# A change to a kernel

A Trainium2 kernel in raw Bass. Each change is traced through the code before it is run; then its result is given, and at the end why.

## The inputs

From the reference program:

~~~python
kernel_name = 'mk_early_fusion_d2_tok_img768_r4_1d703c'
~~~

The reference program's inputs, by name, type and shape:

~~~text
x: float32 [32, 3, 128, 128]
txt: float32 [32, 32, 192]
L0_tok_weight: float32 [192, 3, 16, 16]
L0_tok_move_bias: float32 [3]
L0_attn_Wq: float32 [192, 192]
L0_attn_bq: float32 [192]
L0_attn_Wk: float32 [192, 192]
L0_attn_bk: float32 [192]
L0_attn_Wv: float32 [192, 192]
L0_attn_bv: float32 [192]
L0_attn_Wo: float32 [192, 192]
L0_attn_bo: float32 [192]
L0_ffn_slots: float32 [64, 192]
L0_ffn_scale: float32 [64]
L0_ffn_fc1_weight: float32 [64, 192, 768]
L0_ffn_fc1_bias: float32 [64, 768]
L0_ffn_fc2_weight: float32 [64, 768, 192]
L0_ffn_fc2_bias: float32 [64, 192]
L0_ffn_norm_weight: float32 [192]
L1_attn_Wq: float32 [192, 192]
L1_attn_Wk: float32 [192, 192]
L1_attn_Wv: float32 [192, 192]
L1_ffn_Wr: float32 [192, 8]
L1_ffn_W1: float32 [8, 192, 768]
L1_ffn_b1: float32 [8, 768]
L1_ffn_W2: float32 [8, 768, 192]
L1_ffn_b2: float32 [8, 192]
~~~

## The kernel

This version passes the check below. Parts that the changes do not touch are left out, as marked.

~~~python
from contextlib import ExitStack
import itertools
import numpy as np
import concourse.bass as bass
from concourse import mybir
F32 = mybir.dt.float32
BF16 = mybir.dt.bfloat16
F32R = mybir.dt.float32r
ALU = mybir.AluOpType
ACT = mybir.ActivationFunctionType
AX = mybir.AxisListType
B = 32
# ... lines 13 to 92 left out
def build(nc, A):
    with ExitStack() as ctx:
# ... lines 95 to 99 left out
        g.ident = sb("ident", [128, 128])
# ... lines 101 to 120 left out
        g.ps = psum
# ... lines 122 to 217 left out
def embed(nc, A, g):
# ... lines 219 to 224 left out
    with ExitStack() as ctx:
# ... lines 226 to 244 left out
        def _(sp):
# ... lines 246 to 255 left out
            sp.dma_start(g.ident[:, :], A["ident"]).then_inc(g.s_const, 16)
# ... lines 257 to 320 left out
def attention0(nc, A, g):
    with ExitStack() as ctx:
# ... lines 323 to 467 left out
        def _(pe):
            pe.wait_ge(g.s_const, 16)
            pe.wait_ge(s_sl, 4)
            for k in range(2):
                mm = pe.transpose(slT_ps[:, k, :], sl[:, k * HALF:(k + 1) * HALF], g.ident[0:NS, 0:NS])
# ... lines 473 to 476 left out
            def transpose_x(b, i):
# ... lines 478 to 480 left out
                for hf in range(2):
                    mm = pe.transpose(bank_x[0:HALF, hf * T:(hf + 1) * T], xn[:, i % 2, hf * HALF:(hf + 1) * HALF],
                                      g.ident[0:T, 0:T])
# ... lines 484 to 514 left out
            def turn(b, i, r):
                for j in range(HG):
                    mm = pe.transpose(bank_pT[r][:, j * T:(j + 1) * T], p[:, i % 2, r * HG + j, :], g.ident[0:T, 0:T])
# ... lines 518 to 556 left out
def keep_clock(pe, g, n, cols=N_CLOCK):
    pe.wait_ge(g.s_ring[0], 16)
    for _ in range(n):
        pe.matmul(g.ps[:, 3, 0:cols], g.ident[:, :], g.ring[0][:, 0:cols], start=True, stop=True)
def dispatch(nc, A, g):
# ... lines 562 to 564 left out
    with ExitStack() as ctx:
# ... lines 566 to 716 left out
        def _(pe):
            def transpose_x(q, i):
                item(pe, s_u, q, 2)
                reused(pe, s_xTs, q, 2)
                for b in range(2):
                    for k in range(2):
                        mm = pe.transpose(b_x[i % 2][:, b, k, :], u[:, q * 2 + b, k * HALF:(k + 1) * HALF],
                                          g.ident[0:T, 0:T])
# ... lines 725 to 731 left out
            def transpose_logits(q, i):
                item(pe, s_lg, q)
                reused(pe, s_dsub, q, 1)
                for b in range(CH):
                    mm = pe.transpose(b_lgT[:, b, :], lg[:, q * CH + b, :],
                                      g.ident[0:T, 0:T])
                mm.then_inc(s_lgT, 1)
            def transpose_weights(q, i):
                item(pe, s_d, q)
                reused(pe, s_dTs, q, 1)
                for b in range(CH):
                    mm = pe.transpose(b_dT[:, b, :], dm[:, i, b, :], g.ident[0:NS, 0:NS])
# ... lines 744 to 746 left out
                for b in range(CH):
                    for r in range(2):
                        mm = pe.matmul(b_cT[64 * r:64 * r + 64, b, :], lg[:, q * CH + b, :], g.ident[0:T, 0:T],
# ... lines 750 to 767 left out
def slot_ffn(nc, A, g):
    with ExitStack() as ctx:
# ... lines 770 to 879 left out
        def _(pe):
# ... lines 881 to 898 left out
            def turn(gr):
                pe.wait_ge(s_hid_a, 2 * gr + 2)
                pe.wait_ge(s_hid_v, 2 * gr + 2)
                for q in range(3):
                    if gr >= 1:
                        pe.wait_ge(s_hb, 3 * (gr - 1) + q + 1)
                    for m in range(4):
                        r, k = (4 * q + m) // FC, (4 * q + m) % FC
                        mm = pe.transpose(b_hT[q][:, 128 * m:128 * (m + 1)], hid[:, r, 128 * k:128 * (k + 1)], g.ident[:, :])
# ... lines 908 to 952 left out
def attention1(nc, A, g):
    with ExitStack() as ctx:
# ... lines 955 to 1119 left out
        def _(pe):
            def transpose_x(b, i):
                item(pe, s_xn, b)
                reused(pe, s_xTs, b, 1)
                for k in range(2):
                    mm = pe.transpose(b_x[:, k, :], xn[:, i % 2, k * HALF:(k + 1) * HALF], g.ident[0:T, 0:T])
                mm.then_inc(s_xTp, 1)
            def transpose_qk(b, i):
                item(pe, s_rot, b)
                reused(pe, s_rTs, b, 1)
                for m in range(4):
                    mm = pe.transpose(b_rT[:, m, :], ra[:, i % 2, m * HALF:(m + 1) * HALF], g.ident[0:T, 0:T])
                mm.then_inc(s_rTp, 1)
            def transpose_p(b, i):
                item(pe, s_exp, b)
                reused(pe, s_pTs, b, 1)
                pe.transpose(b_pT, p[:, i % 2, :], g.ident[0:T, 0:T]).then_inc(s_pTp, 1)
# ... lines 1137 to 1160 left out
            def turn_h(b, i):
# ... lines 1162 to 1164 left out
                for k in range(2):
                    mm = pe.transpose(b_hT[:, k, :], hn[:, i, k * HALF:(k + 1) * HALF], g.ident[0:T, 0:T])
# ... lines 1167 to 1181 left out
def route(nc, A, g):
    with ExitStack() as ctx:
# ... lines 1184 to 1187 left out
        iota, padrow, before, tokid = g.iota, g.padrow, g.before, g.tokid
# ... lines 1189 to 1191 left out
        both = sb("both", [T, B, NE])
# ... lines 1193 to 1290 left out
                src = g.lg if k == 0 else lg2
                link(v.tensor_reduce(m[:, k, :], src[:, :, :], AX.X, ALU.max))
                link(v.tensor_tensor(key[:, :, :], src[:, :, :], wide(m[:, k, :], NE), ALU.is_equal))
                link(v.scalar_tensor_tensor(key[:, :, :], key[:, :, :], -float(NE), experts, ALU.mult, ALU.add))
                if k == 1:
                    v.wait_ge(s_gates, 1)
                link(v.tensor_reduce(place[:, 0, :], key[:, :, :], AX.X, ALU.min))
                link(v.tensor_tensor(oh[:, k, :, :], key[:, :, :], wide(place[:, 0, :], NE), ALU.is_equal))
                if k == 0:
                    v.tensor_scalar(gates[:, :, 2], place[:, 0, :], float(NE), None, ALU.add).then_inc(s_gates, 1)
                    link(v.scalar_tensor_tensor(lg2[:, :, :], oh[:, 0, :, :], -1e30, g.lg[:, :, :], ALU.mult, ALU.add))
            v.tensor_tensor(ex[:, :], m[:, 1, :], m[:, 0, :], ALU.subtract).then_inc(s_d, 1)
            v.tensor_tensor(both[:, :, :], oh[:, 0, :, :], oh[:, 1, :, :], ALU.add).then_inc(s_both, 1)
            v.wait_ge(s_ex, 1)
            link(v.tensor_scalar(c[:, 1, :], ex[:, :], 1.0, None, ALU.add))
            link(v.reciprocal(c[:, 0, :], c[:, 1, :]))
            link(v.tensor_tensor(c[:, 1, :], ex[:, :], c[:, 0, :], ALU.mult))
            v.tensor_copy(gates[:, :, 0], c[:, 1, :]).then_inc(s_gates, 1)
            v.tensor_tensor(gates[:, :, 1], c[:, 0, :], c[:, 1, :], ALU.subtract).then_inc(s_gates, 1)
            v.wait_ge(s_pre, 1)
            link(v.tensor_copy(cnt[:, :, :], b_cnt))
            link(v.tensor_tensor_scan(cum[:, :, :].rearrange("p e b -> p (e b)"), ones[:, :],
                                      cnt[:, :, :].rearrange("p e b -> p (e b)"), 0.0, ALU.mult, ALU.add))
            upto_, n_, tiles, ctiles, shift = (e8[:, i, :] for i in range(5))
            start = e8[:, 5, :]
            link(v.tensor_copy(upto_, cum[:, :, B - 1]))
            link(v.memset(start, 0.0))
            link(v.tensor_copy(e8[:, 5, 1:NE], e8[:, 0, 0:NE - 1]))
            link(v.tensor_tensor(n_, upto_, start, ALU.subtract))
            link(v.tensor_scalar(tiles, n_, 1.0 / 128, 127.0 / 128 - 0.5 + 1.0 / 256, ALU.mult, ALU.add))
            link(v.tensor_scalar(tiles, tiles, MAGIC, None, ALU.add))
            link(v.tensor_scalar(tiles, tiles, -MAGIC, None, ALU.add))
            link(v.tensor_tensor_scan(ctiles, ones[:, 0:NE], tiles, 0.0, ALU.mult, ALU.add))
            link(v.tensor_tensor(shift, ctiles, tiles, ALU.subtract))
            link(v.scalar_tensor_tensor(shift, shift, 128.0, start, ALU.mult, ALU.subtract))
            link(v.tensor_tensor(pos, pos, cnt[0:T, :, :], ALU.subtract))
            link(v.tensor_tensor(pos, b_intra, pos, ALU.add))
            link(v.tensor_tensor(pos, pos, wide(shift[0:T, :], B), ALU.add))
            for k in range(2):
                link(v.tensor_tensor(key[:, :, :], pos.rearrange("p e b -> p b e"), oh[:, k, :, :], ALU.mult))
                link(v.tensor_reduce(place[:, k, :], key[:, :, :], AX.X, ALU.add))
            link(v.tensor_scalar(tile[:, :, :], place[:, :, :], 1.0 / 128, -0.5 + 1.0 / 256, ALU.mult, ALU.add))
            link(v.tensor_scalar(tile[:, :, :], tile[:, :, :], MAGIC, None, ALU.add))
            link(v.tensor_scalar(tile[:, :, :], tile[:, :, :], -MAGIC, None, ALU.add))
            link(v.scalar_tensor_tensor(row[:, :, :], tile[:, :, :], -128.0, place[:, :, :], ALU.mult, ALU.add))
            link(v.tensor_copy(tile_b[:, :, :], tile[:, :, :]))
            v.wait_ge(s_many, 2)
            def along(x, n):
                return x.unsqueeze(1).broadcast_to([T, n, PART])
            for q in range(NP):
                i, k = q % 2, q * PART // B
                cols = slice(PART * q % B, PART * q % B + PART)
                if q >= 2:
                    v.wait_ge(s_part, q - 1)
                v.tensor_tensor(occ[:, i, :, :], many[:, 0:NTILES, :], along(tile_b[:, k, cols], NTILES),
                                ALU.is_equal).then_inc(s_occ, 1)
                v.tensor_tensor(ohp[:, i, :, :], many[:, :, :], along(row[:, k, cols], 128), ALU.is_equal).then_inc(s_ohp, 1)
                v.wait_ge(s_occ, q + 1)
                v.tensor_scalar(info[:, i, 0, :, :], occ[:, i, :, :], tokid[:, 0:1], None, ALU.mult).then_inc(s_ohp, 1)
                v.tensor_tensor(info[:, i, 1, :, :], occ[:, i, :, :], along(number[:, cols], NTILES), ALU.mult).then_inc(s_ohp, 1)
            link(v.tensor_tensor(tge[:, :, :], wide(iota[:, 0:NTILES], NE),
                                 ctiles.unsqueeze(1).broadcast_to([128, NTILES, NE]), ALU.is_ge))
            link(v.tensor_reduce(g.tef[:, :], tge[:, :, :], AX.X, ALU.add))
            link(v.tensor_scalar(g.tef[:, :], g.tef[:, :], float(NE - 1), None, ALU.min))
            link(v.tensor_copy(g.te[:, :], g.tef[:, :]))
            v.wait_ge(s_list, 1)
            link(v.tensor_copy(lst[:, 0, :], b_list[:, 0, :]))
            link(v.tensor_scalar(lst[:, 1, :], lst[:, 0, :], 1.0, None, ALU.min))
            link(v.scalar_tensor_tensor(lst[:, 2, :], b_list[:, 1, :], float(T), lst[:, 0, :], ALU.mult, ALU.add))
            link(v.scalar_tensor_tensor(lst[:, 2, :], lst[:, 1, :], padrow[:, 1:2], lst[:, 2, :], ALU.mult, ALU.add))
            link(v.tensor_scalar(g.idx[:, :], lst[:, 2, :], padrow[:, 0:1], None, ALU.add))
        @block.tensor
        def _(pe):
            pe.wait_ge(s_both, 1)
            flat = both[:, :, :].rearrange("p b e -> p e b")
            pe.matmul(b_intra, before[:, :], flat, start=True, stop=True)
            pe.matmul(b_cnt, ones[0:T, 0:128], flat, start=True, stop=True).then_inc(s_pre, 1)
            for q in range(NP):
                pe.wait_ge(s_ohp, (NCH + 1) * (q + 1))
                for j in range(PART):
# ... lines 1371 to 1376 stand in the diff
            return g.phase_sem("x_" + name)
        def sb(name, shape, dt=F32):
            return ctx.enter_context(nc.sbuf_tensor("x_" + name, shape, dt))
        N2 = F // 2
        xg = sb("xg", [128, NX, DX])
        one = sb("one", [128, 128])
        x_hi = sb("x_hi", [128, 2, 128], F32R)
        x_lo = sb("x_lo", [128, 2, 128], F32R)
        hid = sb("hid", [128, F])
        h_hi = sb("h_hi", [128, FC, 128], F32R)
        h_lo = sb("h_lo", [128, FC, 128], F32R)
        b2 = sb("b2", [128, NE, D])
        ys = sb("ys", [128, 2, D])
        mine = sb("mine", [128, UNROLL])
        cw = sb("cw", [128, UNROLL])
        s_mine, s_cw = sem("mine"), sem("cw")
        (s_b2, s_mem, s_one, s_lo_v, s_sum, s_xTp, s_xh, s_xl, s_h1, s_r0, s_r1, s_hTp, s_hh, s_hl, s_y, s_ya, s_ys) = (
            sem(n) for n in ("b2", "mem", "one", "lo_v", "sum", "xTp", "xh", "xl", "h1", "r0", "r1", "hTp", "hh", "hl", "y", "ya",
                             "ys"))
        s_x, s_add = g.s_x, g.s_add
        b_x = g.ps[:, 0, 0:256].rearrange("p (k t) -> p k t", k=2)
        b_h = [g.ps[:, 1 + n, 0:N2] for n in range(2)]
        b_hT = [g.ps[:, 3 + n, 0:3 * 128].rearrange("p (k t) -> p k t", k=3) for n in range(2)]
        b_y = [g.ps[:, 5 + i, 0:2 * D].rearrange("p (two d) -> p two d", two=2) for i in range(2)]
        n_early = len(g.pieces)
        on_pool = [n for n in range(len(g.late_pieces)) if n % 2 == 1]
        on_vector = [n for n in range(len(g.late_pieces)) if n % 2 == 0]
        block = ctx.enter_context(nc.Block())
        @block.sync
        def _(sp):
# ... lines 1407 to 1416 stand in the diff
                        pool.wait_ge(s_xTp, t - NX + 1)
                        pool.wait_ge(s_cw, t - NX + 1)
                    pool.indirect_dma_start(out=xg[:, t % NX, :], out_offset=None, in_=A["xtab"][:, :],
                                            in_offset=bass.IndirectOffsetOnAxis(ap=g.idx[:, t:t + 1], axis=0)
                                            ).then_inc(s_x[t % NX], 16)
                if t == NX - 1:
                    for n in on_pool:
                        pool.wait_ge(g.s_hi, n_early + n + 1)
                        _, full, hi, lo = g.late_pieces[n]
                        pool.tensor_tensor(lo, full, hi.bitcast(F32), ALU.subtract).then_inc(g.s_lo, 1)
                i = t - 4
                if i >= 0:
                    pool.wait_ge(s_ys, i + 1)
                    if i >= 1:
                        pool.wait_ge(s_add, 16 * i)
                    pool.indirect_dma_start(out=A["out"][:, :],
                                            out_offset=bass.IndirectOffsetOnAxis(ap=g.idx[:, i:i + 1], axis=0),
                                            in_=ys[:, i % 2, :], in_offset=None, compute_op=ALU.add).then_inc(s_add, 16)
            pool.wait_ge(s_add, 16 * NTILES)
        @block.scalar
        def _(act):
            def x_copy(i, u):
                item(act, s_xTp, i)
                reused(act, s_h1, i, 1, 2)
                act.activation(x_hi[:, :, :], b_x, ACT.Copy).then_inc(s_xh, 1)
            def relu(i, u):
                reused(act, s_hTp, i, 1, 2)
                act.wait_ge(s_h1, i * 2 + 1)
                act.activation(hid[:, 0:N2], b_h[0], ACT.Relu).then_inc(s_r0, 1)
            def turn_copy(i, u):
                reused(act, s_y, i, 1)
                for n in range(2):
                    act.wait_ge(s_hTp, i * 2 + n + 1)
                    act.activation(h_hi[:, 3 * n:3 * n + 3, :], b_hT[n], ACT.Copy).then_inc(s_hh, 1)
            def weigh(i, u):
                item(act, s_ya, i)
                item(act, s_cw, i)
                act.activation(ys[:, u % 2, :], ys[:, u % 2, :], ACT.Copy, scale=cw[:, u:u + 1]).then_inc(s_ys, 1)
# ... lines 1455 to 1460 stand in the diff
                v.tensor_tensor(lo, full, hi.bitcast(F32), ALU.subtract).then_inc(s_lo_v, 1)
            v.wait_ge(s_b2, 16)
            def x_rest(i, u):
                item(v, s_xh, i)
                v.tensor_tensor(x_lo[:, 0, :], b_x[:, 0, :], x_hi[:, 0, :].bitcast(F32), ALU.subtract)
                v.tensor_tensor(x_lo[0:64, 1, :], b_x[0:64, 1, :], x_hi[0:64, 1, :].bitcast(F32),
                                ALU.subtract).then_inc(s_xl, 1)
            def gate(i, u):
                item(v, s_xh, i)
                v.tensor_tensor(mine[:, u:u + 1], xg[:, u, DK + 2:DK + 3], g.tef[:, bass.ds(i, 1)], ALU.is_equal).then_inc(s_mine, 1)
                item(v, s_mine, i)
                reused(v, s_ys, i, UNROLL)
                v.scalar_tensor_tensor(cw[:, u:u + 1], xg[:, u, DK + 1:DK + 2], mine[:, u:u + 1], xg[:, u, DK:DK + 1],
                                       ALU.mult, ALU.add).then_inc(s_cw, 1)
            def relu(i, u):
                reused(v, s_hTp, i, 1, 2)
                v.wait_ge(s_h1, i * 2 + 2)
                v.tensor_scalar(hid[:, N2:F], b_h[1], 0.0, None, ALU.max).then_inc(s_r1, 1)
            def turn_rest(i, u):
                for n in range(2):
                    v.wait_ge(s_hh, i * 2 + n + 1)
                    v.tensor_tensor(h_lo[:, 3 * n:3 * n + 3, :], b_hT[n], h_hi[:, 3 * n:3 * n + 3, :].bitcast(F32),
                                    ALU.subtract).then_inc(s_hl, 1)
            def add_bias(i, u):
                e = v.value_load(g.te[0:1, bass.ds(i, 1)], min_val=0, max_val=NE - 1)
                item(v, s_y, i)
                if not isinstance(i, int) or i >= 2:
                    v.wait_ge(s_add, i * 16 - 16)
                v.tensor_tensor(ys[:, u % 2, :].unsqueeze(1), b_y[u % 2][:, 0, :].unsqueeze(1), b2[:, bass.ds(e, 1), :],
                                ALU.add).then_inc(s_sum, 1)
                item(v, s_sum, i)
                v.tensor_tensor(ys[:, u % 2, :], b_y[u % 2][:, 1, :], ys[:, u % 2, :], ALU.add).then_inc(s_ya, 1)
# ... lines 1493 to 1498 stand in the diff
            regs = [pe.alloc_register(f"tile_expert{u}") for u in range(UNROLL)]
            def pick(i, u):
                pe.reg_load(regs[u], g.te[0:1, bass.ds(i, 1)])
            def expert(u):
                return pe.snap(regs[u], min_val=0, max_val=NE - 1)
            def weights(w, rows, e, cols):
                return w[0:rows, bass.ds(e, 1), cols].rearrange("p a f -> p (a f)")
            def transpose_x(i, u):
                if isinstance(i, int):
                    pe.wait_ge(s_x[u], 16 * (i // NX + 1))
                else:
                    pe.wait_ge(s_x[u], (i - u) * (16 // NX) + 16)
                reused(pe, s_xl, i, 1)
                for k in range(2):
                    mm = pe.transpose(b_x[:, k, :], xg[:, u, k * 128:(k + 1) * 128], g.ident[:, :])
                mm.then_inc(s_xTp, 1)
            def first(i, u):
                e = expert(u)
                item(pe, s_xl, i)
                terms = ((x_hi, 0, g.w_lo["a"], 128), (x_hi, 0, g.w_hi["a"], 128), (x_lo, 0, g.w_hi["a"], 128),
                         (x_hi, 1, g.w_lo["b"], 128), (x_lo, 1, g.w_hi["b"], 66))
                for n in range(2):
                    for m, (x, k, w, rows) in enumerate(terms):
                        mm = pe.matmul(b_h[n], x[0:rows, k, :], weights(w, rows, e, slice(n * N2, (n + 1) * N2)),
                                       start=(m == 0), stop=(m == len(terms) - 1))
                    mm.then_inc(s_h1, 1)
            def turn(i, u):
                item(pe, s_r0, i)
                item(pe, s_r1, i)
                reused(pe, s_hl, i, 1, 2)
                for n in range(2):
                    for k in range(3):
                        c = 3 * n + k
                        mm = pe.transpose(b_hT[n][:, k, :], hid[:, c * 128:(c + 1) * 128], g.ident[:, :])
                    mm.then_inc(s_hTp, 1)
            def second(i, u):
                if isinstance(i, int) and i == 0:
                    pe.wait_ge(g.s_lo, n_early + len(on_pool))
                    pe.wait_ge(s_lo_v, len(on_vector))
                e = expert(u)
                reused(pe, s_ya, i, 2)
                for k in range(FC):
                    pe.wait_ge(s_hl, i * 2 + k // 3 + 1)
                    pe.matmul(b_y[u % 2], h_hi[:, k, :], g.w_pairs[:, :, k, bass.ds(e, 1), :].rearrange("p two a d -> p two (a d)"),
                              start=(k == 0), stop=False)
                    mm = pe.matmul(b_y[u % 2][:, 1, :], h_lo[:, k, :], g.w_pairs[:, 1, k, bass.ds(e, 1), :].rearrange(
                        "p a d -> p (a d)"), start=False, stop=(k == FC - 1))
                mm.then_inc(s_y, 1)
            steps(pe, NTILES, [(pick, 0), (transpose_x, 0), (second, 2), (turn, 1), (first, 0)])
def lay_out(i):
    a = {k: np.asarray(v) for k, v in i.items()}
    x = a["x"]
    xs = np.zeros_like(x)
    xs[:, :, 1:, 1:] = x[:, :, :-1, :-1]
    n = 128 // PATCH
    xs = xs.reshape(B, CIN, n, PATCH, n, PATCH).transpose(3, 5, 1, 0, 2, 4).reshape(KC, 128, B * n * n)
    w = a["L0_tok_weight"].transpose(2, 3, 1, 0).reshape(KP, D)
    kw = (np.arange(KP) // CIN) % PATCH
    q = {
        "x_patches": xs,
        "txt": a["txt"],
        "tok_w": w,
        "tok_move": np.tile(a["L0_tok_move_bias"], KP // CIN).reshape(KC, 128).T,
        "tok_keep": (kw != 0).astype(np.float32).reshape(KC, 128).T,
        "ident": np.eye(128, dtype=np.float32),
        "head_mask": np.kron(np.ones((HH // 2, 1)), np.kron(np.eye(2), np.ones((DH, 1)))).astype(np.float32),
        "a0_wqk": np.concatenate([np.concatenate([a["L0_attn_Wq"], a["L0_attn_Wk"]], 1),
                                  np.concatenate([a["L0_attn_bq"], a["L0_attn_bk"]])[None]], 0),
        "a0_wv": np.concatenate([a["L0_attn_Wv"], a["L0_attn_bv"][None]], 0),
        "a0_bo": a["L0_attn_bo"],
    }
    by_place = np.arange(NS).reshape(2, NGR, SC).transpose(0, 2, 1).reshape(NS)
    q.update({"norm_w": a["L0_ffn_norm_weight"], "slots": a["L0_ffn_slots"][by_place],
              "slot_scale": a["L0_ffn_scale"][by_place], "fc2_b": a["L0_ffn_fc2_bias"][by_place]})
    w1 = a["L0_ffn_fc1_weight"].reshape(2, NGR, 2, 2, KQ, 64, F)
    q["slot_w1"] = w1.transpose(1, 2, 0, 5, 3, 4, 6).reshape(2 * NGR, 128, UNIT)
    w2 = a["L0_ffn_fc2_weight"].reshape(2, NGR, SC, FC, 128, D)
    q["slot_w2"] = w2.transpose(1, 0, 4, 2, 3, 5).reshape(2 * NGR, 128, UNIT)
    q["slot_b1"] = a["L0_ffn_fc1_bias"].reshape(2, NGR, SC, FC, 128).transpose(4, 1, 0, 3, 2).reshape(128, NS * FC)
    theta = np.float32(10000.0) ** (-2.0 * np.arange(D // 2, dtype=np.float32) / np.float32(D))
# ... lines 1579 to 1616 left out
~~~

## The check

Each version is built for the chip and then run in the instruction-level simulator with its race detector on. The run must end, and the outputs must be finite and agree with the reference within bounds. A version can fail by a data race, a semaphore race, a deadlock, NaN or inf, wrong values, a read of memory that it has not written, or a refusal by the build. The simulator fills memory that was never written with NaN and refuses most reads of bytes that still belong to an earlier tile.

## Change 1, to the kernel above

~~~diff
--- before.py
+++ after.py
@@ -1371,6 +1371,8 @@
                     mm = pe.matmul(b_list, ohp[:, q % 2, :, j], info[:, q % 2, :, :, j], start=(q == 0 and j == 0),
                                    stop=(q == NP - 1 and j == PART - 1))
                 mm.then_inc(s_list if q == NP - 1 else s_part, 1)
+            for _ in range(34):
+                pe.transpose(g.ps[:, 7, 0:128], g.ident[:, :], g.ident[:, :])
 def expert_tiles(nc, A, g):
     with ExitStack() as ctx:
         def sem(name):
@@ -1407,10 +1409,6 @@
             sp.dma_start(b2[:, :, :], A["moe_b2"].unsqueeze(0).broadcast_to([128, NE, D])).then_inc(s_b2, 16)
         @block.gpsimd
         def _(pool):
-            pool.memset(one[:, :], 1.0).then_inc(s_mem, 1)
-            pool.wait_ge(s_mem, 1)
-            pool.tensor_copy(x_lo[64:128, 1, :], one[64:128, :]).then_inc(s_one, 1)
-            pool.wait_ge(s_one, 1)
             for t in range(NTILES + 4):
                 if t < NTILES:
                     if t >= NX:
@@ -1455,6 +1453,9 @@
             steps(act, NTILES, [(relu, 1), (x_copy, 0), (turn_copy, 1), (weigh, 2)])
         @block.vector
         def _(v):
+            v.memset(one[:, :], 1.0).then_inc(s_mem, 1)
+            v.wait_ge(s_mem, 1)
+            v.tensor_copy(x_lo[64:128, 1, :], one[64:128, :]).then_inc(s_one, 1)
             for n in on_vector:
                 v.wait_ge(g.s_hi, n_early + n + 1)
                 _, full, hi, lo = g.late_pieces[n]
@@ -1493,6 +1494,8 @@
             steps(v, NTILES, [(relu, 1), (x_rest, 0), (turn_rest, 1), (add_bias, 2), (gate, 0)])
         @block.tensor
         def _(pe):
+            for _ in range(12):
+                pe.transpose(g.ps[:, 7, 0:128], g.ident[:, :], g.ident[:, :])
             pe.wait_ge(s_one, 1)
             pe.wait_ge(g.s_lo, n_early)
             pe.wait_ge(g.s_b1r, 32)
~~~

### Trace

1. Hunks in order.
   - Hunk 1 appends 34 fp32 PE transposes at the end of `route`'s tensor program. They read `g.ident` and write `g.ps[:, 7, 0:128]`, with no wait and no increment.
   - Hunk 2 removes Pool's memset of `one`, its copy to `x_lo[64:128, 1, :]`, and the increments and waits on `s_mem` and `s_one`.
   - Hunk 3 puts that memset and copy at the head of the vector program, with one wait on `s_mem`.
   - Hunk 4 puts 12 of the same transposes before PE's `pe.wait_ge(s_one, 1)`.

2. Operands of the transpose. `g.ident` is `sb("ident", [128, 128])` with no dtype given, and elsewhere `pe.transpose(..., hid[...], g.ident[:, :])` uses it with fp32 data. Input, identity and output are all 128x128. The output is 512 bytes inside one 2 KiB bank. The allocation of `g.ps` is left out; the Trainium skill's PSUM page gives eight banks, so index 7 is a real bank, and printed views reach bank 6.

3. Who fills `g.ident` before the new reads? The DMA in `embed` carries `.then_inc(g.s_const, 16)`, and PE in `attention0` runs `pe.wait_ge(g.s_const, 16)`. Both new sites come later on PE. No printed line writes `g.ident` again.

4. Can the transposes collide with each other? 34 writes hit the same bytes from one engine, in one row tile. The Trainium skill's TensorE page has matmuls start and complete in program order, so PE against PE is ordered. The 12 in `expert_tiles` follow the 34 on the same queue.

5. Bank 7 inside `expert_tiles`: `b_x` is bank 0, `b_h` is 1 and 2, `b_hT` is 3 and 4, `b_y` is 5 and 6. All PSUM views of the phase are printed and none is 7. A transpose clears has_written bits only in its own bank, so the `b_y` accumulations in 5 and 6 keep theirs.

6. Bank 7 inside `route`. After the last q, `mm.then_inc(s_list ...)` fires and the transposes start at once, while vector wakes on `v.wait_ge(s_list, 1)` and reads `b_list[:, 0, :]` and `b_list[:, 1, :]`. If `b_list` lay in bank 7, this would be a race and overwritten data. `b_intra` and `b_cnt` are read earlier: vector copies `b_cnt` and adds `b_intra` before it produces `occ` and `ohp`, and PE waits `s_ohp` up to `(NCH + 1) * NP` before its last matmuls. Those two are thus finished even if they were in bank 7. The banks of `b_list` and of any other view are assigned in lines left out, so this place stays open; no printed line puts a view in 7.

7. The removed Pool block. Its waits were `s_mem >= 1` and `s_one >= 1`, both on Pool itself. Nothing Pool does next reads `one` or `x_lo`: at t=0 it gathers into `xg[:, 0, :]`, and at t=NX-1 it subtracts into `lo` after `g.s_hi`. Its loop gates `s_xTp`, `s_cw`, `s_ys`, `s_add` keep their counts.

8. The vector block. The memset writes `one`, increments `s_mem` to 1, vector waits for 1, then the copy reads `one[64:128, :]`. That wait covers the same-engine read after write. The copy has one SBUF input and starts at partition 64 on both sides. Its F32R output is a type vector already writes in `x_rest`. Increment totals remain 1 for `s_mem` and 1 for `s_one`, each with a single incrementing engine.

9. Does the copy overlap later vector writes? `x_rest` writes `x_lo[:, 0, :]` and `x_lo[0:64, 1, :]`; the copy owns partitions 64 to 127 of slot 1. They are disjoint. The reader is `(x_lo, 1, g.w_hi["b"], 66)`, rows 0 to 65, so rows 64 and 65 need the ones. PE passes `pe.wait_ge(s_one, 1)` before `first`, at tile 0, a middle tile and the last alike, since nobody rewrites those rows.

10. Could the new order deadlock? PE waits on `s_one`, and vector raises it before any wait except `s_mem`, so it comes even before the `g.s_hi` wait. The 12 transposes wait on nothing. No cycle is made.

11. Do `one` and `x_lo` reuse `route`'s bytes? Vector's last `route` work follows `s_list`, after PE's reads of `ohp` and `info`. Pool wrote the same tensors at the phase start before, and sync starts `b2` there unguarded; the phase boundary itself is in unprinted code. Vector's own start comes after the wait in its last `link(...)` of `route`, which narrows what is left to Pool, ScalarE and DMA work of `route`.

12. Weighing. Moving the ones keeps both orderings, and the warm-up writes meet no printed reader. The riskiest new access is the 34 writes to bank 7 beside vector's read of `b_list`; its bank is not printed, so it stays the residual risk. For `x_lo`, `pe.wait_ge(s_one, 1)` closes the new writer. The forecast is a pass, with a data race on bank 7 as the main alternative.

Verdict before the run: it passes the check (chance of passing: 87 in 100).

### Result

The version passed the check. It also gave the right result on a Trainium2 chip.

## Why change 1 passed

A near version failed with a data race:

~~~text
RaceCondition: Serialization hazard (Pool instruction with Q7 core 4 reading SBUF partitions 64-79 then Pool instruction with Q7 core 0 reading SBUF partitions 64-79): the earlier instruction completes at semaphore $106 >= 16 and engine Pool has only waited for $106 >= 0 when the current instruction issues; two Q7 cores both reading, or both writing, the same 16 SBUF partitions at the same time can corrupt data and hang the Pool engine (seen on trn2 hardware). Make the Pool engine wait for the earlier instruction's completion before it issues the current one.
Earlier instruction:
[cut]
~~~

From that version to this one:

~~~diff
--- before.py
+++ after.py
@@ -1410,5 +1410,4 @@
         @block.gpsimd
         def _(pool):
-            pool.memset(one[:, :], 1.0).then_inc(s_mem, 1)
             for t in range(NTILES + 4):
                 if t < NTILES:
@@ -1419,7 +1418,4 @@
                                             in_offset=bass.IndirectOffsetOnAxis(ap=g.idx[:, t:t + 1], axis=0)
                                             ).then_inc(s_x[t % NX], 16)
-                if t == 0:
-                    pool.wait_ge(s_mem, 1)
-                    pool.tensor_copy(x_lo[64:128, 1, :], one[64:128, :]).then_inc(s_one, 1)
                 if t == NX - 1:
                     for n in on_pool:
@@ -1458,4 +1454,7 @@
         @block.vector
         def _(v):
+            v.memset(one[:, :], 1.0).then_inc(s_mem, 1)
+            v.wait_ge(s_mem, 1)
+            v.tensor_copy(x_lo[64:128, 1, :], one[64:128, :]).then_inc(s_one, 1)
             for n in on_vector:
                 v.wait_ge(g.s_hi, n_early + n + 1)
~~~

The risk sat in Pool's queue. The near version issued the t=0 gather, `pool.indirect_dma_start(out=xg[:, t % NX, :], ...)`, and then `pool.tensor_copy(x_lo[64:128, 1, :], one[64:128, :])`, with only `pool.wait_ge(s_mem, 1)` between them.

Counted from start partition 64, the copy gives partitions 64-79 to Q7 core 0. The message has core 4 reading the same partitions in an earlier instruction that completes at `$106 >= 16`. The increment of 16 points to the gather, likely on `s_x[0]`; the message as shown does not name the pair. Pool had waited for `$106 >= 0` only.

The rule comes from the message: two Q7 cores must not both read, or both write, the same 16 partitions at once, so Pool must wait for the earlier completion. The settled core map supplies the count from the start partition.

Here `v.tensor_copy(x_lo[64:128, 1, :], one[64:128, :]).then_inc(s_one, 1)` runs on vector, so Pool has no copy starting at 64 beside the gathers. The kernel before the change kept the copy on Pool but ran it before the gathers, and `pool.wait_ge(s_one, 1)` held them back.

The data path stays ordered by `v.wait_ge(s_mem, 1)` and PE's `pe.wait_ge(s_one, 1)`. The diff between the two versions touches no transposes, so they did not cause the near failure.

The trace in hindsight. The forecast was right. Steps 8 and 9 decided the data path: the wait between memset and copy, rows 64 and 65, and the gate on `s_one`.

Step 7 is incomplete: it asked whether Pool later reads `one` or `x_lo`, and never which Q7 cores touch partitions 64-79, so the engine move was not credited with taking the start-64 copy off Pool's queue.

Step 6 rested on unprinted banks, step 11 on the unprinted phase boundary, and step 3 assumed the phase order. The pass settles for the checker that bank 7 meets no unordered `b_list` read and that the early vector writes meet no unordered earlier reader. The correct chip result agrees but proves no ordering.

To carry over. When a Pool compute instruction whose operands start at a nonzero partition is moved next to a Pool indirect DMA, count its Q7 cores from that start and look for a Pool wait on the earlier instruction's completion; moving the work to another engine also needs its data waits rechecked.
